# A change to a kernel

A Trainium2 kernel in raw Bass. Each change is traced through the code before it is run; then its result is given, and at the end why.

## The inputs

From the reference program:

~~~python
kernel_name = 'mk_lm_tower_d1_tok_ids256_r4_9adb26'
~~~

The reference program's inputs, by name, type and shape:

~~~text
x: int32 [32, 256]
L0_tok_a_n: float32 [50257, 64]
L0_tok_b_n: float32 [50257, 64]
L0_tok_rule_transform: float32 [100, 64, 64]
L0_tok_token_rules: int32 [50257]
L0_tok_proj_w: float32 [64, 64]
L0_tok_proj_b: float32 [64]
L0_attn_w_qkv: float32 [1536, 64]
L0_attn_w_out: float32 [64, 512]
L0_attn_b_out: float32 [64]
L0_ffn_Wg: float32 [64, 8]
L0_ffn_bg: float32 [8]
L0_ffn_W1: float32 [8, 64, 128]
L0_ffn_b1: float32 [8, 128]
L0_ffn_W2: float32 [8, 128, 64]
L0_ffn_b2: float32 [8, 64]
~~~

## The kernel

This version passes the check below. Parts that the changes do not touch are left out, as marked.

~~~python
from contextlib import ExitStack
import concourse.bass as bass
from concourse import mybir
from concourse.alu_op_type import AluOpType as ALU
F32, F16, BF16 = mybir.dt.float32, mybir.dt.float16, mybir.dt.bfloat16
I32, U32 = mybir.dt.int32, mybir.dt.uint32
ACT = mybir.ActivationFunctionType
AX = mybir.AxisListType
P = 128
EPS = 1e-5
PI = 3.141592653589793
ROUND = 12582912.0
RSQRT_SEED = 1597463007.0
NEWTON = 3
SPLIT = 16384.0
FAR, MASKED = -60000.0, 32768.0
class Steps:
    def __init__(self, eng, sem, base=0):
        self.eng, self.sem, self.base, self.n = eng, sem, base, 0
    def go(self, ins):
        ins.then_inc(self.sem, 1)
        self.n += 1
    def sync(self, alone=None):
        self.eng.wait_ge(self.sem, self.base + self.n)
        if alone is not None:
            self.eng.sem_inc(alone, 1)
    def then(self, ins, alone=None):
        self.go(ins)
        self.sync(alone)
def wait_past(eng, sem, value):
    if not isinstance(value, int) or value > 0:
        eng.wait_ge(sem, value)
def program(nc, x, tables, rule_transform, token_rules, proj_w, proj_b, w_qkv, w_out, b_out,
            wg, bg, w1, b1, w2, b2, out):
    B, S = x.shape
    V, NR = token_rules.shape[0], rule_transform.shape[0]
    D = proj_w.shape[0]
    H = w_qkv.shape[0] // (3 * D)
    E, _, HID = w1.shape
    T = B * S
    TPS = S // P
    NC = T // P
    W = 32
    SLOTS = T // W + NR
    SPT = P // W
    NG = SLOTS // SPT
    assert SLOTS % SPT == 0
    NPOS = SLOTS * W
    GB = 8
    NB_FULL, NB_REST = NG // GB, NG % GB
    NBATCH = NB_FULL + (NB_REST > 0)
    QB = GB * SPT
    SPG = 2
    TG = SPG * TPS
    NGRP = B // SPG
    GT = TG * P
    RB = 8
    CPB = 5
    with ExitStack() as ctx:
        def sb(name, shape, dt):
            return ctx.enter_context(nc.sbuf_tensor(name, shape, dt))
        def sem(name):
            return ctx.enter_context(nc.semaphore(name))
        bank = [ctx.enter_context(nc.psum_tensor(f"bank{i}", [P, 512], F32)) for i in range(8)]
        by_position = nc.dram_tensor("by_position", (NPOS, D), F32).ap()
# ... lines 66 to 71 left out
        before = sb("before", [P, P], BF16)
# ... lines 73 to 108 left out
        NH = 8
# ... lines 110 to 123 left out
        h_all = sb("h_all", [P, NC, D], F32)
# ... lines 125 to 172 left out
        NT = TG * (2 * H + 2)
        NT1, NT2 = TG * 2 * H, TG * (2 * H + 1)
        lsq = later("lsq", [P, 2, TG, D], F32)
        lsum = later("lsum", [P, 2, TG], F32)
        lssq = later("lssq", [P, 2, TG], F32)
        nt_u = later("nt_u", [P, NT], F32)
# ... lines 179 to 181 left out
        x1 = [later(f"x1_{p}", [P, TG, D], F32) for p in range(2)]
# ... lines 183 to 186 left out
        ksv = later("ksv", [P, TG, H], F32)
        xs = later("xs", [P, TG, H, D], F32)
# ... lines 189 to 193 left out
        x1_c = later("x1_c", [P, TG, D], F32)
        x2 = later("x2", [P, TG, D], F32)
        x2_16 = later("x2_16", [P, TG, 2, D], F16)
        x2_t = [later(f"x2_t{p}", [P, GT], F16) for p in range(2)]
# ... lines 198 to 204 left out
        x2m_t = [later(f"x2m_t{p}", [D + 2 * E, GT], F16) for p in range(2)]
# ... lines 206 to 239 left out
            sem("slots_mapped"), sem("mapped_ready"), [sem(f"mapped_out{p}") for p in range(2)])
        h_in = [sem(f"h_in{i}") for i in range(NGRP)]
        h_arrived = sem("h_arrived")
        ln1_steps, kvn_steps, ln2_steps, mask_steps, m_steps, h2_ready = (
            sem(n) for n in ("ln1_steps", "kvn_steps", "ln2_steps", "mask_steps", "m_steps", "h2_ready"))
        far_ready = sem("far_ready")
        hb_ready, h2_kept = sem("hb_ready"), sem("h2_kept")
        x1_turned, x1_t_ready, rs_steps = sem("x1_turned"), sem("x1_t_ready"), sem("rs_steps")
        kv_done, sq_ready, sums_ready = sem("kv_done"), sem("sq_ready"), sem("sums_ready")
        xs_ready, g_done, g_ready = sem("xs_ready"), sem("g_done"), sem("g_ready")
        t_done, t_ready, m_done, attn_done = sem("t_done"), sem("t_ready"), sem("m_done"), sem("attn_done")
        x2_turned, x2_t_ready = sem("x2_turned"), sem("x2_t_ready")
        gate_done, mask_turned, mask_t_ready = sem("gate_done"), sem("mask_turned"), sem("mask_t_ready")
        w1_done, gelu_ready, w2_done = sem("w1_done"), sem("gelu_ready"), sem("w2_done")
        y_t_ready, back_done, out_ready, out_sent = (
            sem(n) for n in ("y_t_ready", "back_done", "out_ready", "out_sent"))
        pe_waited, dve_waited, act_waited, pool_waited = (
            sem(n) for n in ("pe_waited", "dve_waited", "act_waited", "pool_waited"))
        LN_STEPS = 5 + 3
        KVN_STEPS = 2 + 1
        ANGLE_STEPS = 3
        RS_STEPS = 2 + 3 * NEWTON
        MASK_STEPS = 3 + 2 * TG + 3
        M_STEPS = 4
        halves = 2 * TG
        def tiles_of(k):
            return GB if k < NB_FULL else NB_REST
        MAPPED = sum(-(-tiles_of(k) * SPT // 8) for k in range(NBATCH))
        FIRST_REST = 2 * (NB_FULL // 2 - 1)
        def cols_by(c):
            return c + 1 + c // 2 + 1
        def at_work(i):
            return tuple(0 <= g < NGRP for g in (i, i - 1, i - 2, i - 3, i + 1, i + 2))
        block = ctx.enter_context(nc.Block())
        @block.sync
        def _(sp):
            sp.dma_start(ids[:, :].rearrange("p (b s) -> p b s", s=TPS),
                         x.rearrange("b (p s) -> p b s", s=TPS)).then_inc(ids_in, 16)
            sp.dma_start(fold[0:D, :].rearrange("d (r e) -> d r e", e=D),
                         rule_transform.rearrange("r d e -> d r e")).then_inc(fold_in, 16)
            sp.dma_start(pwb[:, 0:D], proj_w).then_inc(fold_in, 16)
            sp.dma_start(pwb[:, D:D + 1], proj_b.rearrange("(d o) -> d o", o=1)).then_inc(fold_in, 16)
            sp.dma_start(wn[:, :, :], w_qkv.rearrange("(g e) d -> e g d", e=D)).then_inc(qkv_in, 16)
            sp.dma_start(wo[:, :], w_out).then_inc(wo_in, 16)
            for half in range(2):
                sp.dma_start(w1f[half * D:(half + 1) * D, :, :],
                             w1.rearrange("e d h -> d e h")).then_inc(w1_in, 16)
            sp.dma_start(w2f[:, :, :], w2.rearrange("e h d -> h e d")).then_inc(w2_in, 16)
            for half in range(2):
                sp.dma_start(wgf[half * D:(half + 1) * D, :], wg).then_inc(small_in, 16)
            sp.wait_ge(cleared, 3)
            sp.dma_start(back_w[D + E:D + 2 * E, :], b2).then_inc(small_in, 16)
            sp.dma_start(b1t[:, :], b1).then_inc(small_in, 16)
            sp.dma_start(bg_all[:, :], bg.partition_broadcast(P)).then_inc(small_in, 16)
            sp.dma_start(bo_all[:, :], b_out.partition_broadcast(P)).then_inc(small_in, 16)
            posv = by_position[0:NB_FULL * QB * W, :].rearrange("(k q p) d -> k p q d", p=W, q=QB)
            def store(k, par):
                sp.wait_ge(mapped_ready, 4 * (k + 1))
                sp.dma_start(posv[k], mapped[par].rearrange("p (q d) -> p q d", d=D)
                             ).then_inc(mapped_out[par], 16)
            with sp.Fori(0, NB_FULL // 2) as k:
                store(2 * k, 0)
                store(2 * k + 1, 1)
            if NB_FULL % 2:
                store(NB_FULL - 1, 0)
            if NB_REST:
                sp.wait_ge(mapped_ready, MAPPED)
                sp.dma_start(by_position[NB_FULL * QB * W:NPOS, :].rearrange("(q p) d -> p q d", p=W),
                             mapped[NB_FULL % 2][:, 0:NB_REST * SPT * D].rearrange("p (q d) -> p q d", d=D)
                             ).then_inc(mapped_out[NB_FULL % 2], 16)
            outv = out.rearrange("(g q) (p s) d -> g p q (s d)", q=SPG, s=TPS)
            with sp.Fori(0, NGRP) as g:
                sp.wait_ge(out_ready, g + 1)
                sp.dma_start(outv[g], outb[:, :, :].rearrange("p (q s) d -> p q (s d)", s=TPS)
                             ).then_inc(out_sent, 16)
            sp.wait_ge(out_sent, 16 * NGRP)
        @block.gpsimd
        def _(pool):
            def triangle(c, t, base):
                c.then(pool.memset(t[:, :], 0.0))
                c.then(pool.affine_select(t[:, :], t[:, :], pattern=[[-1, P]], compare_op=ALU.is_ge,
                                          fill=1.0, base=base, channel_multiplier=1))
            def identity(c, t, off, diagonal):
                n = t.shape[1]
                c.then(pool.memset(t[:, :], off))
                c.then(pool.affine_select(t[:, :], t[:, :], pattern=[[-1, n]], compare_op=ALU.not_equal,
                                          fill=diagonal, base=0, channel_multiplier=1))
            def count(c, t, first=0):
                c.then(pool.iota(t[:, :], pattern=[[1, t.shape[1]]], base=first, channel_multiplier=0,
                                 allow_small_or_imprecise_dtypes=True))
# ... lines 330 to 378 left out
            def arrived(g):
                pool.wait_ge(h_in[g], 16 * TG)
                pool.sem_inc(h_arrived, 1)
                pool.tensor_tensor(hb_all[:, g * TG:(g + 1) * TG, :], h_all[:, g * TG:(g + 1) * TG, :],
                                   bo_all[:, :].unsqueeze(1).broadcast_to([P, TG, D]), ALU.add).then_inc(hb_ready, 1)
            for g in range(NGRP):
                for t in range(g * TG, (g + 1) * TG):
# ... lines 386 to 390 left out
            arrived(NGRP - 1)
            def keep_h2(g, par):
                pool.wait_ge(h2_ready, g + 1)
                wait_past(pool, out_sent, 16 * g)
                pool.sem_inc(pool_waited, 1)
                pool.tensor_copy(outb[:, :, :], h2[par]).then_inc(h2_kept, 1)
            keep_h2(0, 0)
            keep_h2(1, 1)
            with pool.Fori(1, NGRP // 2) as k:
                keep_h2(2 * k, 0)
                keep_h2(2 * k + 1, 1)
        @block.scalar
        def _(act):
            act.wait_ge(wc_done, 1)
            act.activation(wc[:, 0:H, :], bank[4][0:D, :].rearrange("p (h d) -> p h d", d=D), ACT.Copy).then_inc(wc_ready, 1)
            act.activation(wc[:, H:2 * H, :], bank[5][0:D, :].rearrange("p (h d) -> p h d", d=D), ACT.Copy).then_inc(wc_ready, 1)
            act.wait_ge(wot_done, 1)
            act.activation(wo_t[:, :, :], bank[7][0:D, :].rearrange("p (h d) -> p h d", d=D), ACT.Copy).then_inc(wot_ready, 1)
            act.wait_ge(fro_copied, 1)
            act.activation(fro_root[:, :], fro_all[:, :], ACT.Sqrt).then_inc(root_ready, 1)
            act.wait_ge(pq_done, 1)
            for i in range(2):
                act.activation(p_t[:, :, i * D:(i + 1) * D],
                               bank[2][:, 0:H // 2 * D].rearrange("p (h d) -> p h d", d=D), ACT.Copy).then_inc(pq_ready, 1)
            act.activation(q_w[:, :, :], bank[3][0:D, :].rearrange("p (h d) -> p h d", d=D), ACT.Copy,
                           scale=1.0 / S).then_inc(pq_ready, 1)
            with act.Fori(0, FOLD_LOOPS) as k:
                for j in range(4):
                    act.wait_ge(folded_done, 4 * k + j + 1)
                    act.activation(fold[0:D + 1, bass.ds(FOLD * (4 * k + j), FOLD)], bank[j][0:D + 1, 0:FOLD],
                                   ACT.Copy).then_inc(folded, 1)
            def trigs(k, tiles):
                lo, hi = trig[:, bass.ds(k * GB, tiles), 0, :], trig[:, bass.ds(k * GB, tiles), 1, :]
                act.wait_ge(angles_ready, k + 1)
                act.sem_inc(act_waited, 1)
                act.activation(lo, hi, ACT.Abs).then_inc(trig_ready, 1)
                act.wait_ge(trig_ready, 3 * k + 1)
                act.sem_inc(act_waited, 1)
                act.activation(hi, hi, ACT.Sin, scale=2 * PI / V).then_inc(trig_ready, 1)
                act.activation(lo, lo, ACT.Sin, scale=-2 * PI / V, bias=half_pi[:, 0:1]).then_inc(trig_ready, 1)
            def turned_evac(k, par, tiles):
                wait_past(act, slots_mapped, 4 * (k - 1))
                for j in range(2):
                    n = min(max(tiles - 4 * j, 0), 4)
                    if n:
                        act.wait_ge(feats_turned, 2 * k + j + 1)
                        act.activation(feats_t[par][0:D + 1, 4 * j * P:(4 * j + n) * P], bank[4 + j][0:D + 1, 0:n * P],
                                       ACT.Copy).then_inc(feats_t_ready, 1)
            def mapped_evac(half, par, tiles, js):
                k = 2 * half + par
                if 0 in js:
                    wait_past(act, mapped_out[par], 16 * half)
                for j in js:
                    n = min(max(tiles * SPT - 8 * j, 0), 8)
                    if n:
                        act.wait_ge(slots_mapped, 4 * k + j + 1)
                        act.activation(mapped[par][:, 8 * j * D:(8 * j + n) * D],
                                       bank[j][0:W, 0:n * D], ACT.Copy).then_inc(mapped_ready, 1)
            def batch(half, par, tiles, tiles1, tiles2):
                k = 2 * half + par
                if tiles2:
                    trigs(k + 2, tiles2)
                mapped_evac(half, par, tiles, (0, 1))
                if tiles1:
                    turned_evac(k + 1, 1 - par, tiles1)
                mapped_evac(half, par, tiles, (2, 3))
# ... lines 457 to 467 left out
            def x1_evac(g, par):
                act.wait_ge(x1_turned, g + 1)
                wait_past(act, attn_done, g - 1)
                act.activation(x1_t[par][:, :], bank[1][:, :].bitcast(F16)[:, 0:GT], ACT.Copy).then_inc(x1_t_ready, 1)
            def square(g, j):
                act.wait_ge(kv_done, halves * g + j + 1)
                wait_past(act, sums_ready, halves * g + j - 3)
                act.activation(sq[:, j % 4, :], bank[j % 2][:, :], ACT.Square).then_inc(sq_ready, 1)
            def g_evac(g):
                for s in range(SPG):
                    act.wait_ge(g_done, SPG * g + s + 1)
                    act.activation(g_sb[:, s, :], bank[2 + s][0:D, :], ACT.Copy).then_inc(g_ready, 1)
            def t_evac(g, s):
                wait_past(act, m_done, g)
                act.wait_ge(t_done, SPG * g + s + 1)
                act.activation(t_sb[:, :, s, :], bank[2 + s][:, 0:H // 2 * D].rearrange("p (h d) -> p h d", d=D),
                               ACT.Copy).then_inc(t_ready, 1)
            act.wait_ge(const_made, CONSTS)
            act.activation(w1_m[D:D + 2 * E, :, :], far[:, :, :], ACT.Copy).then_inc(far_ready, 1)
            def x2_evac(g, par):
                act.wait_ge(x2_turned, g + 1)
                wait_past(act, w1_done, E * (g - 1))
                x2_turned_16 = bank[7][:, :].bitcast(F16)
                act.activation(x2_t[par][:, :], x2_turned_16[:, 0:GT], ACT.Copy).then_inc(x2_t_ready, 1)
                act.activation(x2m_t[par][0:D, :], x2_turned_16[0:D, 0:GT], ACT.Copy).then_inc(x2_t_ready, 1)
            def mask_evac(g, par):
                act.wait_ge(mask_turned, g + 1)
                wait_past(act, back_done, g - 1)
                masks = bank[7][0:2 * E, :].bitcast(BF16)[:, 0:GT]
                act.activation(x2m_t[par][D:D + 2 * E, :], masks, ACT.Copy).then_inc(mask_t_ready, 1)
                act.activation(y_t[par][D:D + 2 * E, :], masks, ACT.Copy).then_inc(mask_t_ready, 1)
            def gelu(g, e):
                act.wait_ge(w1_done, E * g + e + 1)
                wait_past(act, w2_done, E * g + e - 1)
                act.activation(hid[:, e % 2, :], bank[4 + e % 2][:, :], ACT.Gelu, bias=b1t[:, e:e + 1],
                               scale=scale_dn[:, 2 * H + e:2 * H + e + 1]).then_inc(gelu_ready, 1)
            def y_evac(g, par):
                act.wait_ge(w2_done, E * g + E)
                wait_past(act, back_done, g - 1)
                act.activation(y_t[par][0:D, :], bank[6][0:D, :], ACT.Copy).then_inc(y_t_ready, 1)
            def step(i, par, att, mid, ffn, end, more, _):
                def squares(*js):
                    if att:
                        for j in js:
                            square(i, j)
                def gelus(*es):
                    if ffn:
                        for e in es:
                            gelu(i - 2, e)
                squares(0, 1)
                if mid:
                    t_evac(i - 1, 0)
                squares(2, 3)
                if mid:
                    t_evac(i - 1, 1)
                squares(4, 5, 6, 7)
                if ffn:
                    mask_evac(i - 2, par)
                if end:
                    for e in (5, 6, 7):
                        gelu(i - 3, e)
                gelus(0)
                if end:
                    y_evac(i - 3, 1 - par)
                gelus(1)
                if att:
                    g_evac(i)
                gelus(2)
                if mid:
                    x2_evac(i - 1, 1 - par)
                if more:
                    x1_evac(i + 1, 1 - par)
                gelus(3, 4)
            x1_evac(0, 0)
            for i in range(4):
                step(i, i % 2, *at_work(i))
# ... lines 544 to 549 left out
        def _(pe):
# ... lines 551 to 568 left out
            pe.matmul(bank[6][:, 2 * H:2 * H + E], ones_f[0:D, :], fro[:, 2 * H:2 * H + E], start=True, stop=False)
            pe.matmul(bank[6][:, 2 * H:2 * H + E], ones_f[:, :], b1sq[:, :], start=False, stop=True).then_inc(fro_done, 1)
            pe.wait_ge(wc_ready, 2)
            pe.wait_ge(wot_ready, 1)
# ... lines 573 to 616 left out
            def turn(k, tiles):
                pe.wait_ge(feats_ready, k + 1)
                wait_past(pe, feats_t_ready, 2 * k)
                for j in range(2):
                    for t in range(4 * j, min(4 * j + 4, tiles)):
                        ins = pe.transpose(bank[4 + j][0:D + 1, (t - 4 * j) * P:(t - 4 * j + 1) * P], feats[:, t, :],
                                           eye_f[:, :])
                    if 4 * j < tiles:
                        ins.then_inc(feats_turned, 1)
            def map_slots(k, par, tiles, js):
                for j in js:
# ... lines 628 to 642 left out
                    ins.then_inc(slots_mapped, 1)
            def batch(k, par, tiles, tiles1):
                map_slots(k, par, tiles, (0, 1))
                if tiles1:
                    turn(k + 1, tiles1)
                map_slots(k, par, tiles, (2, 3))
# ... lines 649 to 660 left out
            def x1_turn(g):
                pe.wait_ge(ln1_steps, LN_STEPS * (g + 1))
                wait_past(pe, sq_ready, halves * g)
                for t in range(TG):
                    ins = pe.transpose(bank[1][:, :].bitcast(F16)[:, t * P:(t + 1) * P],
                                       x1_16[:, t, :, :].rearrange("p a d -> p (a d)"), eye_16[:, :])
                ins.then_inc(x1_turned, 1)
            def kv(g, par, j):
                if j == 0:
                    pe.wait_ge(x1_t_ready, g + 1)
                wait_past(pe, sq_ready, halves * g + j - 1)
                cols = slice(j % 2 * H * D, (j % 2 + 1) * H * D)
                lhs = x1_t[par][:, j // 2 * P:(j // 2 + 1) * P]
                pe.matmul(bank[j % 2][:, :], lhs, wkv_h[:, cols], start=True, stop=False)
                pe.matmul(bank[j % 2][:, :], lhs, wkv_l[:, cols], start=False, stop=True).then_inc(kv_done, 1)
            def gram(g, par):
                wait_past(pe, m_steps, M_STEPS * g)
                wait_past(pe, h2_ready, g)
                for s in range(SPG):
                    for t in range(TPS):
                        pe.wait_ge(xs_ready, TG * g + s * TPS + t + 1)
                        ins = pe.matmul(bank[2 + s][0:D, :], x1[par][:, s * TPS + t, :],
                                        xs[:, s * TPS + t, :, :].rearrange("p h d -> p (h d)"),
                                        start=(t == 0), stop=(t == TPS - 1))
                    ins.then_inc(g_done, 1)
            def times_q(g, s):
                pe.wait_ge(g_ready, SPG * g + s + 1)
                pe.sem_inc(pe_waited, 1)
                for h in range(H):
                    ins = pe.matmul(bank[2 + s][h % 2 * D:(h % 2 + 1) * D, h // 2 * D:(h // 2 + 1) * D],
                                    g_sb[:, s, h * D:(h + 1) * D], q_w[:, h, :], start=True, stop=True)
                ins.then_inc(t_done, 1)
            def p_times(g):
                pe.wait_ge(t_ready, SPG * (g + 1))
                for h in range(H // 2):
                    ins = pe.matmul(bank[2][:, 0:SPG * D], p_t[:, h, :], t_sb[:, h, :, :].rearrange("p s d -> p (s d)"),
                                    start=(h == 0), stop=(h == H // 2 - 1))
                ins.then_inc(m_done, 1)
            def attend(g, par):
                pe.wait_ge(m_steps, M_STEPS * (g + 1))
                for t in range(TG):
                    for part in range(3):
                        ins = pe.matmul(bank[3][:, t * D:(t + 1) * D], x1_t[par][:, t * P:(t + 1) * P],
                                        m_3[:, part, t // TPS * D:(t // TPS + 1) * D], start=(part == 0), stop=(part == 2))
                ins.then_inc(attn_done, 1)
            def x2_turn(g):
                pe.wait_ge(ln2_steps, LN_STEPS * (g + 1))
                wait_past(pe, out_ready, g - 1)
                for t in range(TG):
                    ins = pe.transpose(bank[7][:, :].bitcast(F16)[:, t * P:(t + 1) * P],
                                       x2_16[:, t, :, :].rearrange("p a d -> p (a d)"), eye_16[:, :])
                ins.then_inc(x2_turned, 1)
            def gate(g, par):
                pe.wait_ge(x2_t_ready, 2 * (g + 1))
                for t in range(TG):
                    for part in range(3):
                        ins = pe.matmul(bank[7][:, t * E:(t + 1) * E], x2_t[par][:, t * P:(t + 1) * P], wg_3[:, part, :],
                                        start=(part == 0), stop=(part == 2))
                ins.then_inc(gate_done, 1)
            def mask_turn(g):
                pe.wait_ge(mask_steps, MASK_STEPS * (g + 1))
                for t in range(TG):
                    ins = pe.transpose(bank[7][0:2 * E, :].bitcast(BF16)[:, t * P:(t + 1) * P],
                                       mask[:, t, :, :].rearrange("p a e -> p (a e)"), eye_bf[:, :])
                ins.then_inc(mask_turned, 1)
            def up(g, par, e):
                if e == 0:
                    pe.wait_ge(mask_t_ready, 2 * (g + 1))
                wait_past(pe, gelu_ready, E * g + e - 1)
                o = bank[4 + e % 2][:, :]
                pe.matmul(o, w1_h[:, e, :], x2_t[par][:, :], start=True, stop=False)
                pe.matmul(o, w1_m[:, e, :], x2m_t[par][:, :], start=False, stop=True).then_inc(w1_done, 1)
            def down(g, e):
                pe.wait_ge(gelu_ready, E * g + e + 1)
                if e == 0:
                    wait_past(pe, y_t_ready, g)
                pe.matmul(bank[6][0:D, :], w2f[:, e, :], hid[:, e % 2, :], start=(e == 0), stop=(e == E - 1)
                          ).then_inc(w2_done, 1)
            def back(g, par, masks):
                pe.wait_ge(y_t_ready, g + 1)
                pe.wait_ge(mask_t_ready, 2 * masks)
                wait_past(pe, out_ready, g)
                for t in range(TG):
                    o = bank[7][:, t * D:(t + 1) * D]
                    ins = pe.matmul(o, y_t[par][:, t * P:(t + 1) * P], back_w[:, :], start=True, stop=True)
                ins.then_inc(back_done, 1)
            def step(i, par, att, mid, ffn, end, more, _):
                def kvs(*js):
                    if att:
                        for j in js:
                            kv(i, par, j)
                def expert(e):
                    if ffn:
                        up(i - 2, par, e)
                        down(i - 2, e - 1)
                kvs(0, 1)
                if mid:
                    times_q(i - 1, 0)
                kvs(2, 3)
                if mid:
                    times_q(i - 1, 1)
                kvs(4, 5, 6)
                if mid:
                    p_times(i - 1)
                kvs(7)
                if ffn:
                    mask_turn(i - 2)
                if end:
                    for e in (5, 6):
                        up(i - 3, 1 - par, e)
                        down(i - 3, e - 1)
                if mid:
                    attend(i - 1, 1 - par)
                if end:
                    up(i - 3, 1 - par, 7)
                    down(i - 3, 6)
                if ffn:
                    up(i - 2, par, 0)
                if end:
                    down(i - 3, 7)
                if ffn:
                    up(i - 2, par, 1)
                    down(i - 2, 0)
                if end:
                    back(i - 3, 1 - par, i - 1 if mid or ffn else NGRP)
                if att:
                    gram(i, par)
                expert(2)
                if mid:
                    x2_turn(i - 1)
                if more:
                    x1_turn(i + 1)
                expert(3)
                if mid:
                    gate(i - 1, 1 - par)
                expert(4)
            pe.wait_ge(const_made, CONSTS)
            pe.wait_ge(far_ready, 1)
            pe.wait_ge(weights_ready, 1)
            pe.wait_ge(mapped_ready, MAPPED)
            x1_turn(0)
            for i in range(4):
                step(i, i % 2, *at_work(i))
            with pe.Fori(2, NGRP // 2 - 1) as k:
                step(2 * k, 0, *at_work(4))
                step(2 * k + 1, 1, *at_work(4))
# ... lines 807 to 809 left out
        def _(dve):
# ... lines 811 to 830 left out
            s.then(dve.tensor_tensor(b1sq[:, :], b1t[:, :], b1t[:, :], ALU.mult))
            dve.tensor_reduce(fro[:, 2 * H:2 * H + E], t3, AX.X, ALU.add).then_inc(fro_ready, 1)
            dve.wait_ge(fro_done, 1)
            s.then(dve.tensor_scalar(fro_all[:, 0:2 * H], bank[6][:, 0:2 * H], 1e-20, None, ALU.add))
# ... lines 835 to 927 left out
            def angles(k, tiles):
                s = Steps(dve, angle_steps, ANGLE_STEPS * k)
                lo, hi = trig[:, bass.ds(k * GB, tiles), 0, :], trig[:, bass.ds(k * GB, tiles), 1, :]
                s.then(dve.tensor_tensor(lo, spos_f[:, bass.ds(k * GB, tiles)].unsqueeze(2).broadcast_to([P, tiles, D]),
                                         freq[:, :].unsqueeze(1).broadcast_to([P, tiles, D]), ALU.mult))
                s.then(dve.tensor_scalar(hi, lo, 1.0 / V, ROUND, ALU.mult, ALU.add))
                s.then(dve.tensor_scalar(hi, hi, ROUND, float(V), ALU.subtract, ALU.mult))
                assert s.n == ANGLE_STEPS
                dve.tensor_tensor(hi, lo, hi, ALU.subtract).then_inc(angles_ready, 1)
            def features(k, tiles):
                dve.wait_ge(rows_arrived, k + 1)
                dve.wait_ge(trig_ready, 3 * (k + 1))
                wait_past(dve, feats_turned, 2 * k)
                r = rows[:, bass.ds(k * GB * 2 * D, tiles * 2 * D)]
                dve.tensor_tensor(r, r, trig[:, bass.ds(k * GB, tiles), :, :].rearrange("p t a d -> p (t a d)"), ALU.mult
                                  ).then_inc(feats_steps, 1)
                dve.wait_ge(feats_steps, k + 1)
                r4 = r.rearrange("p (t a d) -> p t a d", a=2, d=D)
                dve.tensor_tensor(feats[:, 0:tiles, 0:D], r4[:, :, 0, :], r4[:, :, 1, :], ALU.add
                                  ).then_inc(feats_ready, 1)
# ... lines 948 to 959 left out
            def rsqrt(i):
                s = Steps(dve, rs_steps, RS_STEPS * i)
                u, n, y, t = nt_u[:, :], nt_i[:, :], nt_y[:, :], nt_t[:, :]
                s.then(dve.tensor_scalar(n, u.bitcast(I32), 1, None, ALU.logical_shift_right))
                s.then(dve.tensor_scalar(y.bitcast(I32), n, -1.0, RSQRT_SEED, ALU.mult, ALU.add))
                for _ in range(NEWTON):
                    s.then(dve.tensor_tensor(t, y, y, ALU.mult))
                    s.then(dve.scalar_tensor_tensor(t, t, -0.5, u, ALU.mult, ALU.mult))
                    s.then(dve.scalar_tensor_tensor(y, t, 1.5, y, ALU.add, ALU.mult))
                assert s.n == RS_STEPS
            def center_ops(s, h, which, full, col):
                s.then(dve.tensor_reduce(lsum[:, which, :], h, AX.X, ALU.add))
                s.then(dve.scalar_tensor_tensor(full, lsum[:, which, :].unsqueeze(2).broadcast_to([P, TG, D]),
                                                -1.0 / D, h, ALU.mult, ALU.add))
                s.then(dve.tensor_tensor(lsq[:, which, :, :], full, full, ALU.mult))
                s.then(dve.tensor_reduce(lssq[:, which, :], lsq[:, which, :, :], AX.X, ALU.add))
                s.then(dve.tensor_scalar(nt_u[:, col:col + TG], lssq[:, which, :], 1.0 / D, EPS, ALU.mult, ALU.add))
                assert s.n == 5
            def normals(*which):
                for s, centred, full, _, col in which:
                    s.n = 5
                    s.go(dve.tensor_tensor(full, centred, nt_y[:, col:col + TG].unsqueeze(2).broadcast_to([P, TG, D]),
                                           ALU.mult))
                for s, _, full, halves16, _ in which:
                    s.sync()
                    s.go(dve.tensor_copy(halves16[:, :, 0, :], full))
                for s, _, full, halves16, _ in which:
                    s.sync()
                    s.go(dve.tensor_tensor(halves16[:, :, 1, :], full, halves16[:, :, 0, :], ALU.subtract))
                for s, *_ in which:
                    s.sync()
                    assert s.n == LN_STEPS
            def h_of(g):
                return h_all[:, bass.ds(TG * g, TG), :]
            def ln1_center(g):
                dve.wait_ge(h_arrived, g + 1)
                center_ops(Steps(dve, ln1_steps, LN_STEPS * g), h_of(g), 0, x1_c[:, :, :], NT1)
            def ln1_of(g, par):
                wait_past(dve, g_done, SPG * (g - 1))
                wait_past(dve, x1_turned, g)
                return Steps(dve, ln1_steps, LN_STEPS * g), x1_c[:, :, :], x1[par], x1_16, NT1
            def sums(g, j):
                dve.wait_ge(sq_ready, halves * g + j + 1)
                dve.tensor_reduce(ssq[:, j // 2, j % 2 * H:(j % 2 + 1) * H],
                                  sq[:, j % 4, :].rearrange("p (h d) -> p h d", d=D), AX.X, ALU.add
                                  ).then_inc(sums_ready, 1)
            def kv_norms(g):
                s = Steps(dve, kvn_steps, KVN_STEPS * g)
                dve.wait_ge(sums_ready, halves * (g + 1))
                u = nt_u[:, 0:NT1].rearrange("p (t k) -> p t k", k=2 * H)
                s.then(dve.tensor_tensor(u, ssq[:, :, :], inv_c2[:, :].unsqueeze(1).broadcast_to([P, TG, 2 * H]), ALU.mult))
                s.then(dve.tensor_scalar(nt_u[:, 0:NT1], nt_u[:, 0:NT1], EPS, None, ALU.add))
            def scale_x(g, par):
                s = Steps(dve, kvn_steps, KVN_STEPS * g)
                s.n = 2
                y = nt_y[:, 0:NT1].rearrange("p (t a h) -> p t a h", a=2, h=H)
                s.then(dve.tensor_tensor(ksv[:, :, :], y[:, :, 0, :], y[:, :, 1, :], ALU.mult))
                assert s.n == KVN_STEPS
                wait_past(dve, g_done, SPG * g)
                for t in range(TG):
                    dve.tensor_tensor(xs[:, t, :, :], x1[par][:, t, :].unsqueeze(1).broadcast_to([P, H, D]),
                                      ksv[:, t, :].unsqueeze(2).broadcast_to([P, H, D]), ALU.mult).then_inc(xs_ready, 1)
            def split_m(g):
                s = Steps(dve, m_steps, M_STEPS * g)
                dve.wait_ge(m_done, g + 1)
                wait_past(dve, attn_done, g)
                m = bank[2][:, 0:SPG * D]
                s.then(dve.tensor_copy(m_3[:, 0, :], m))
                s.then(dve.tensor_tensor(m_r[:, :], m, m_3[:, 0, :], ALU.subtract))
                s.then(dve.tensor_copy(m_3[:, 1, :], m_r[:, :]))
                s.then(dve.tensor_tensor(m_3[:, 2, :], m_r[:, :], m_3[:, 1, :], ALU.subtract))
                assert s.n == M_STEPS
            def add_attention(g, par):
                dve.wait_ge(hb_ready, g + 1)
                wait_past(dve, h2_kept, g - 1)
                dve.wait_ge(attn_done, g + 1)
                dve.tensor_tensor(h2[par], bank[3][:, 0:TG * D].rearrange("p (t d) -> p t d", d=D),
                                  hb_all[:, bass.ds(TG * g, TG), :], ALU.add).then_inc(h2_ready, 1)
            def ln2_center(g, par):
                dve.wait_ge(h2_ready, g + 1)
                center_ops(Steps(dve, ln2_steps, LN_STEPS * g), h2[par], 1, x2[:, :, :], NT2)
            def ln2_of(g):
                wait_past(dve, x2_turned, g)
                return Steps(dve, ln2_steps, LN_STEPS * g), x2[:, :, :], x2[:, :, :], x2_16, NT2
            def choose(g):
                s = Steps(dve, mask_steps, MASK_STEPS * g)
                dve.wait_ge(gate_done, g + 1)
                wait_past(dve, mask_turned, g)
                s.then(dve.tensor_tensor(score[:, :, :], bank[7][:, 0:TG * E].rearrange("p (t e) -> p t e", e=E),
                                         bg_all[:, :].unsqueeze(1).broadcast_to([P, TG, E]), ALU.add), alone=dve_waited)
                for t in range(TG):
                    s.go(dve.max(top[:, t, :], score[:, t, :]))
                s.sync(alone=dve_waited)
                for t in range(TG):
                    s.go(dve.max_index(top_at[:, t, :], top[:, t, :], score[:, t, :]))
                s.sync()
                s.then(dve.tensor_copy(top_f[:, :, :], top_at[:, :, 0:2]))
                for n, one in enumerate((is0, is1)):
                    s.go(dve.tensor_tensor(one[:, :, :], expert_iota[:, :].unsqueeze(1).broadcast_to([P, TG, E]),
                                             top_f[:, :, n:n + 1].broadcast_to([P, TG, E]), ALU.is_equal))
                s.sync()
                s.then(dve.tensor_tensor(mask[:, :, 1, :], is0[:, :, :], is1[:, :, :], ALU.add))
                s.then(dve.tensor_scalar(mask[:, :, 0, :], mask[:, :, 1, :], -MASKED, MASKED, ALU.mult, ALU.add))
                assert s.n == MASK_STEPS
            def finish(g):
                dve.wait_ge(back_done, g + 1)
                dve.wait_ge(h2_kept, g + 1)
                dve.tensor_tensor(outb[:, :, :], bank[7][:, 0:TG * D].rearrange("p (t d) -> p t d", d=D),
                                  outb[:, :, :], ALU.add).then_inc(out_ready, 1)
            def step(i, par, att, mid, ffn, end, more, more2):
                if att:
                    for j in range(halves):
                        sums(i, j)
                    kv_norms(i)
                if mid:
                    split_m(i - 1)
                    add_attention(i - 1, 1 - par)
                    ln2_center(i - 1, 1 - par)
                if att or mid:
                    rsqrt(i + 1)
                if att:
                    scale_x(i, par)
                if end:
                    finish(i - 3)
                if mid and more:
                    normals(ln2_of(i - 1), ln1_of(i + 1, 1 - par))
                elif mid:
                    normals(ln2_of(i - 1))
                elif more:
                    normals(ln1_of(i + 1, 1 - par))
                if more2:
                    ln1_center(i + 2)
                if mid:
                    choose(i - 1)
            dve.memset(nt_u[:, :], 1.0).then_inc(cleared, 1)
            dve.wait_ge(cleared, 12)
            ln1_center(0)
            rsqrt(0)
            normals(ln1_of(0, 0))
            ln1_center(1)
            for i in range(4):
                step(i, i % 2, *at_work(i))
            with dve.Fori(2, NGRP // 2 - 1) as k:
                step(2 * k, 0, *at_work(4))
                step(2 * k + 1, 1, *at_work(4))
            for i in range(NGRP - 2, NGRP + 3):
                step(i, i % 2, *at_work(i))
CONST_FIRST = 2 + 2 + 1
CONST_SORT = 4 + 4
CONSTS = 2 + 2 + 1 + 2
FOLD = 400
FOLD_LOOPS = 4
RANK_BANKS = 13
def kernel(**inputs):
# ... lines 1114 to 1124 left out
    for name, a in laid.items():
        a = np.ascontiguousarray(a)
        arrays[f"in_{name}"] = a
        args.append(nc.dram_tensor(f"in_{name}", a.shape, mybir.dt.from_np(a.dtype), kind="ExternalInput").ap())
    shape = (*laid["x"].shape, laid["L0_tok_proj_w"].shape[0])
    out = nc.dram_tensor("out_0", shape, F32, kind="ExternalOutput").ap()
# ... lines 1131 to 1134 left out
~~~

## The check

Each version is built for the chip and then run in the instruction-level simulator with its race detector on. The run must end, and the outputs must be finite and agree with the reference within bounds. A version can fail by a data race, a semaphore race, a deadlock, NaN or inf, wrong values, a read of memory that it has not written, or a refusal by the build. The simulator fills memory that was never written with NaN and refuses most reads of bytes that still belong to an earlier tile.

## Change 1, to the kernel above

~~~diff
--- before.py
+++ after.py
@@ -240,9 +240,10 @@
             sem("slots_mapped"), sem("mapped_ready"), [sem(f"mapped_out{p}") for p in range(2)])
         h_in = [sem(f"h_in{i}") for i in range(NGRP)]
         h_arrived = sem("h_arrived")
-        ln1_steps, kvn_steps, ln2_steps, mask_steps, m_steps, h2_ready = (
-            sem(n) for n in ("ln1_steps", "kvn_steps", "ln2_steps", "mask_steps", "m_steps", "h2_ready"))
-        far_ready = sem("far_ready")
+        ln1_steps, kvn_steps, xs_second, ln2_steps, mask_steps, m_steps, h2_ready = (
+            sem(n) for n in ("ln1_steps", "kvn_steps", "xs_second", "ln2_steps", "mask_steps", "m_steps", "h2_ready"))
+        pool_steps = sem("pool_steps")
+        far_ready, x2m_t_ready = sem("far_ready"), sem("x2m_t_ready")
         hb_ready, h2_kept = sem("hb_ready"), sem("h2_kept")
         x1_turned, x1_t_ready, rs_steps = sem("x1_turned"), sem("x1_t_ready"), sem("rs_steps")
         kv_done, sq_ready, sums_ready = sem("kv_done"), sem("sq_ready"), sem("sums_ready")
@@ -255,7 +256,11 @@
             sem(n) for n in ("y_t_ready", "back_done", "out_ready", "out_sent"))
         pe_waited, dve_waited, act_waited, pool_waited = (
             sem(n) for n in ("pe_waited", "dve_waited", "act_waited", "pool_waited"))
-        LN_STEPS = 5 + 3
+        CENTER_STEPS = 6
+        LN_STEPS = CENTER_STEPS + 3
+        HALVES = [D >> k for k in range(1, D.bit_length())]
+        POOL_STEPS = 2 * len(HALVES) + 3
+        POOL_JOINS = 2
         KVN_STEPS = 2 + 1
         ANGLE_STEPS = 3
         RS_STEPS = 2 + 3 * NEWTON
@@ -271,6 +276,21 @@
         def at_work(i):
             return tuple(0 <= g < NGRP for g in (i, i - 1, i - 2, i - 3, i + 1, i + 2))
         block = ctx.enter_context(nc.Block())
+        def h_of(g):
+            return h_all[:, bass.ds(TG * g, TG), :]
+        def center_ops(s, h, which, full, col):
+            e = s.eng
+            s.then(e.tensor_reduce(lsum[:, which, :], h, AX.X, ALU.add))
+            s.then(e.tensor_scalar(lsum[:, which, :], lsum[:, which, :], 1.0 / D, None, ALU.mult))
+            s.then(e.tensor_tensor(full, h, lsum[:, which, :].unsqueeze(2).broadcast_to([P, TG, D]), ALU.subtract))
+            s.then(e.tensor_tensor(lsq[:, which, :, :], full, full, ALU.mult))
+            s.then(e.tensor_reduce(lssq[:, which, :], lsq[:, which, :, :], AX.X, ALU.add))
+            s.then(e.tensor_scalar(nt_u[:, col:col + TG], lssq[:, which, :], 1.0 / D, EPS, ALU.mult, ALU.add))
+            assert s.n == CENTER_STEPS
+        def scale_tiles(e, done, par, tiles):
+            for t in tiles:
+                e.tensor_tensor(xs[:, t, :, :], x1[par][:, t, :].unsqueeze(1).broadcast_to([P, H, D]),
+                                ksv[:, t, :].unsqueeze(2).broadcast_to([P, H, D]), ALU.mult).then_inc(done, 1)
         @block.sync
         def _(sp):
             sp.dma_start(ids[:, :].rearrange("p (b s) -> p b s", s=TPS),
@@ -394,11 +414,47 @@
                 wait_past(pool, out_sent, 16 * g)
                 pool.sem_inc(pool_waited, 1)
                 pool.tensor_copy(outb[:, :, :], h2[par]).then_inc(h2_kept, 1)
-            keep_h2(0, 0)
-            keep_h2(1, 1)
-            with pool.Fori(1, NGRP // 2) as k:
-                keep_h2(2 * k, 0)
-                keep_h2(2 * k + 1, 1)
+            def scale_second(g, par):
+                pool.wait_ge(kvn_steps, KVN_STEPS * (g + 1))
+                wait_past(pool, g_done, SPG * g)
+                scale_tiles(pool, xs_second, par, range(TPS, TG))
+            def ln1_center(g):
+                s = Steps(pool, pool_steps, POOL_STEPS * (g - POOL_JOINS - 2))
+                pool.wait_ge(ln1_steps, LN_STEPS * g)
+                pool.sem_inc(pool_waited, 1)
+                h, part = h_of(g), lsq[:, 0, :, :]
+                def halve(of, n):
+                    s.then(pool.tensor_tensor(part[:, :, 0:n], of[:, :, 0:n], of[:, :, n:2 * n], ALU.add),
+                           alone=pool_waited)
+                halve(h, D // 2)
+                for n in HALVES[1:]:
+                    halve(part, n)
+                s.then(pool.tensor_scalar(lsum[:, 0, :], part[:, :, 0:1].rearrange("p t o -> p (t o)"), 1.0 / D, None,
+                                          ALU.mult), alone=pool_waited)
+                s.then(pool.tensor_tensor(x1_c[:, :, :], h, lsum[:, 0, :].unsqueeze(2).broadcast_to([P, TG, D]),
+                                          ALU.subtract), alone=pool_waited)
+                s.then(pool.tensor_tensor(part, x1_c[:, :, :], x1_c[:, :, :], ALU.mult), alone=pool_waited)
+                for n in HALVES:
+                    halve(part, n)
+                assert s.n == POOL_STEPS
+                pool.tensor_scalar(nt_u[:, NT1:NT1 + TG], part[:, :, 0:1].rearrange("p t o -> p (t o)"), 1.0 / D, EPS,
+                                   ALU.mult, ALU.add).then_inc(ln1_steps, CENTER_STEPS)
+            def step(i, par, att, mid, ffn, end, more, more2):
+                if mid:
+                    keep_h2(i - 1, 1 - par)
+                if att:
+                    scale_second(i, par)
+                if more2:
+                    ln1_center(i + 2)
+            for i in range(1, POOL_JOINS):
+                keep_h2(i - 1, 1 - i % 2)
+            for i in range(POOL_JOINS, 4):
+                step(i, i % 2, *at_work(i))
+            with pool.Fori(2, NGRP // 2 - 1) as k:
+                step(2 * k, 0, *at_work(4))
+                step(2 * k + 1, 1, *at_work(4))
+            for i in range(NGRP - 2, NGRP + 1):
+                step(i, i % 2, *at_work(i))
         @block.scalar
         def _(act):
             act.wait_ge(wc_done, 1)
@@ -487,9 +543,10 @@
             def x2_evac(g, par):
                 act.wait_ge(x2_turned, g + 1)
                 wait_past(act, w1_done, E * (g - 1))
-                x2_turned_16 = bank[7][:, :].bitcast(F16)
-                act.activation(x2_t[par][:, :], x2_turned_16[:, 0:GT], ACT.Copy).then_inc(x2_t_ready, 1)
-                act.activation(x2m_t[par][0:D, :], x2_turned_16[0:D, 0:GT], ACT.Copy).then_inc(x2_t_ready, 1)
+                act.activation(x2_t[par][:, :], bank[7][:, :].bitcast(F16)[:, 0:GT], ACT.Copy).then_inc(x2_t_ready, 1)
+            def x2m_copy(g, par):
+                act.wait_ge(x2_t_ready, g + 1)
+                act.activation(x2m_t[par][0:D, :], x2_t[par][0:D, :], ACT.Copy).then_inc(x2m_t_ready, 1)
             def mask_evac(g, par):
                 act.wait_ge(mask_turned, g + 1)
                 wait_past(act, back_done, g - 1)
@@ -537,6 +594,8 @@
                     x2_evac(i - 1, 1 - par)
                 if more:
                     x1_evac(i + 1, 1 - par)
+                if mid:
+                    x2m_copy(i - 1, 1 - par)
                 gelus(3, 4)
             x1_evac(0, 0)
             for i in range(4):
@@ -673,12 +732,17 @@
                 lhs = x1_t[par][:, j // 2 * P:(j // 2 + 1) * P]
                 pe.matmul(bank[j % 2][:, :], lhs, wkv_h[:, cols], start=True, stop=False)
                 pe.matmul(bank[j % 2][:, :], lhs, wkv_l[:, cols], start=False, stop=True).then_inc(kv_done, 1)
-            def gram(g, par):
+            def gram(g, par, in_front):
                 wait_past(pe, m_steps, M_STEPS * g)
                 wait_past(pe, h2_ready, g)
                 for s in range(SPG):
                     for t in range(TPS):
-                        pe.wait_ge(xs_ready, TG * g + s * TPS + t + 1)
+                        if in_front:
+                            pe.wait_ge(xs_ready, TG * g + s * TPS + t + 1)
+                        elif s == 0:
+                            pe.wait_ge(xs_ready, TPS * (g + POOL_JOINS) + t + 1)
+                        else:
+                            pe.wait_ge(xs_second, TPS * (g - POOL_JOINS) + t + 1)
                         ins = pe.matmul(bank[2 + s][0:D, :], x1[par][:, s * TPS + t, :],
                                         xs[:, s * TPS + t, :, :].rearrange("p h d -> p (h d)"),
                                         start=(t == 0), stop=(t == TPS - 1))
@@ -711,7 +775,7 @@
                                        x2_16[:, t, :, :].rearrange("p a d -> p (a d)"), eye_16[:, :])
                 ins.then_inc(x2_turned, 1)
             def gate(g, par):
-                pe.wait_ge(x2_t_ready, 2 * (g + 1))
+                pe.wait_ge(x2_t_ready, g + 1)
                 for t in range(TG):
                     for part in range(3):
                         ins = pe.matmul(bank[7][:, t * E:(t + 1) * E], x2_t[par][:, t * P:(t + 1) * P], wg_3[:, part, :],
@@ -725,6 +789,7 @@
                 ins.then_inc(mask_turned, 1)
             def up(g, par, e):
                 if e == 0:
+                    pe.wait_ge(x2m_t_ready, g + 1)
                     pe.wait_ge(mask_t_ready, 2 * (g + 1))
                 wait_past(pe, gelu_ready, E * g + e - 1)
                 o = bank[4 + e % 2][:, :]
@@ -744,7 +809,7 @@
                     o = bank[7][:, t * D:(t + 1) * D]
                     ins = pe.matmul(o, y_t[par][:, t * P:(t + 1) * P], back_w[:, :], start=True, stop=True)
                 ins.then_inc(back_done, 1)
-            def step(i, par, att, mid, ffn, end, more, _):
+            def step(i, par, att, mid, ffn, end, more, _, in_front=False):
                 def kvs(*js):
                     if att:
                         for j in js:
@@ -784,15 +849,18 @@
                 if end:
                     back(i - 3, 1 - par, i - 1 if mid or ffn else NGRP)
                 if att:
-                    gram(i, par)
+                    gram(i, par, in_front)
                 expert(2)
                 if mid:
                     x2_turn(i - 1)
                 if more:
                     x1_turn(i + 1)
-                expert(3)
+                if ffn:
+                    up(i - 2, par, 3)
                 if mid:
                     gate(i - 1, 1 - par)
+                if ffn:
+                    down(i - 2, 2)
                 expert(4)
             pe.wait_ge(const_made, CONSTS)
             pe.wait_ge(far_ready, 1)
@@ -800,7 +868,7 @@
             pe.wait_ge(mapped_ready, MAPPED)
             x1_turn(0)
             for i in range(4):
-                step(i, i % 2, *at_work(i))
+                step(i, i % 2, *at_work(i), in_front=i < POOL_JOINS)
             with pe.Fori(2, NGRP // 2 - 1) as k:
                 step(2 * k, 0, *at_work(4))
                 step(2 * k + 1, 1, *at_work(4))
@@ -967,17 +1035,9 @@
                     s.then(dve.scalar_tensor_tensor(t, t, -0.5, u, ALU.mult, ALU.mult))
                     s.then(dve.scalar_tensor_tensor(y, t, 1.5, y, ALU.add, ALU.mult))
                 assert s.n == RS_STEPS
-            def center_ops(s, h, which, full, col):
-                s.then(dve.tensor_reduce(lsum[:, which, :], h, AX.X, ALU.add))
-                s.then(dve.scalar_tensor_tensor(full, lsum[:, which, :].unsqueeze(2).broadcast_to([P, TG, D]),
-                                                -1.0 / D, h, ALU.mult, ALU.add))
-                s.then(dve.tensor_tensor(lsq[:, which, :, :], full, full, ALU.mult))
-                s.then(dve.tensor_reduce(lssq[:, which, :], lsq[:, which, :, :], AX.X, ALU.add))
-                s.then(dve.tensor_scalar(nt_u[:, col:col + TG], lssq[:, which, :], 1.0 / D, EPS, ALU.mult, ALU.add))
-                assert s.n == 5
             def normals(*which):
                 for s, centred, full, _, col in which:
-                    s.n = 5
+                    s.n = CENTER_STEPS
                     s.go(dve.tensor_tensor(full, centred, nt_y[:, col:col + TG].unsqueeze(2).broadcast_to([P, TG, D]),
                                            ALU.mult))
                 for s, _, full, halves16, _ in which:
@@ -989,8 +1049,6 @@
                 for s, *_ in which:
                     s.sync()
                     assert s.n == LN_STEPS
-            def h_of(g):
-                return h_all[:, bass.ds(TG * g, TG), :]
             def ln1_center(g):
                 dve.wait_ge(h_arrived, g + 1)
                 center_ops(Steps(dve, ln1_steps, LN_STEPS * g), h_of(g), 0, x1_c[:, :, :], NT1)
@@ -1009,16 +1067,14 @@
                 u = nt_u[:, 0:NT1].rearrange("p (t k) -> p t k", k=2 * H)
                 s.then(dve.tensor_tensor(u, ssq[:, :, :], inv_c2[:, :].unsqueeze(1).broadcast_to([P, TG, 2 * H]), ALU.mult))
                 s.then(dve.tensor_scalar(nt_u[:, 0:NT1], nt_u[:, 0:NT1], EPS, None, ALU.add))
-            def scale_x(g, par):
+            def scale_x(g, par, all_tiles):
                 s = Steps(dve, kvn_steps, KVN_STEPS * g)
                 s.n = 2
                 y = nt_y[:, 0:NT1].rearrange("p (t a h) -> p t a h", a=2, h=H)
+                wait_past(dve, g_done, SPG * g)
                 s.then(dve.tensor_tensor(ksv[:, :, :], y[:, :, 0, :], y[:, :, 1, :], ALU.mult))
                 assert s.n == KVN_STEPS
-                wait_past(dve, g_done, SPG * g)
-                for t in range(TG):
-                    dve.tensor_tensor(xs[:, t, :, :], x1[par][:, t, :].unsqueeze(1).broadcast_to([P, H, D]),
-                                      ksv[:, t, :].unsqueeze(2).broadcast_to([P, H, D]), ALU.mult).then_inc(xs_ready, 1)
+                scale_tiles(dve, xs_ready, par, range(TG) if all_tiles else range(TPS))
             def split_m(g):
                 s = Steps(dve, m_steps, M_STEPS * g)
                 dve.wait_ge(m_done, g + 1)
@@ -1066,7 +1122,7 @@
                 dve.wait_ge(h2_kept, g + 1)
                 dve.tensor_tensor(outb[:, :, :], bank[7][:, 0:TG * D].rearrange("p (t d) -> p t d", d=D),
                                   outb[:, :, :], ALU.add).then_inc(out_ready, 1)
-            def step(i, par, att, mid, ffn, end, more, more2):
+            def step(i, par, att, mid, ffn, end, more, more2, in_front=False):
                 if att:
                     for j in range(halves):
                         sums(i, j)
@@ -1075,10 +1131,12 @@
                     split_m(i - 1)
                     add_attention(i - 1, 1 - par)
                     ln2_center(i - 1, 1 - par)
+                if more:
+                    dve.wait_ge(ln1_steps, LN_STEPS * (i + 1) + CENTER_STEPS)
                 if att or mid:
                     rsqrt(i + 1)
                 if att:
-                    scale_x(i, par)
+                    scale_x(i, par, in_front)
                 if end:
                     finish(i - 3)
                 if mid and more:
@@ -1087,7 +1145,7 @@
                     normals(ln2_of(i - 1))
                 elif more:
                     normals(ln1_of(i + 1, 1 - par))
-                if more2:
+                if more2 and in_front:
                     ln1_center(i + 2)
                 if mid:
                     choose(i - 1)
@@ -1098,7 +1156,7 @@
             normals(ln1_of(0, 0))
             ln1_center(1)
             for i in range(4):
-                step(i, i % 2, *at_work(i))
+                step(i, i % 2, *at_work(i), in_front=i < POOL_JOINS)
             with dve.Fori(2, NGRP // 2 - 1) as k:
                 step(2 * k, 0, *at_work(4))
                 step(2 * k + 1, 1, *at_work(4))
~~~

### Trace

1. The hunks, in order.
- Semaphores `xs_second`, `pool_steps` and `x2m_t_ready` are added.
- `LN_STEPS` goes from 8 to 9. `CENTER_STEPS` = 6, `HALVES`, `POOL_STEPS` and `POOL_JOINS` = 2 are new.
- `h_of` and `center_ops` become shared, and `scale_tiles` is new. The centring is rewritten as six ops on `lsum`, `lsq`, `nt_u`.
- Pool: the `keep_h2` sequence becomes a `step` that also holds `scale_second` (`xs`, `x1`, `ksv`) and `ln1_center` (`h_all`, `lsq[:,0]`, `lsum[:,0]`, `x1_c`, `nt_u`).
- Scalar: the `x2m_t` copy leaves `x2_evac` (bank 7) and becomes `x2m_copy`, reading `x2_t`.
- PE: `gram` takes new counts, `gate` waits for g+1, `up` waits on `x2m_t_ready`, and `gate` moves between up 3 and down 2.
- Vector: `scale_x` covers half the tiles from group 2 on. A wait on `ln1_steps` precedes `rsqrt`. `ln1_center` runs only in steps 0 and 1.

2. `ln1_steps` values. Group g owns 9g to 9g+9. Vector centres groups 0 and 1 before the loop, and groups 2 and 3 in steps 0 and 1 (`if more2 and in_front: ln1_center(i + 2)`). The new wait `LN_STEPS * (i + 1) + CENTER_STEPS` is 15 at step 0 (own group 1 centring), 24 at step 1 (group 2, centred in step 0) and 33 at step 2 (group 3, centred in step 1). All three are met by Vector's own earlier work. At step 3 it is 42, the centring of group 4, which only Pool performs. Pool waits `LN_STEPS * g` = 36 and its last instruction adds 6. No other engine increments between 36 and 42, so no wait can be met by a mixture.

3. Are Pool's centring buffers free once 36 is reached? 36 follows all of Vector's `normals` for group 3 in step 2, so the last reads of `x1_c` and `nt_u[:, NT1:...]` are complete. Vector's own use of `lsq[:,0]` and `lsum[:,0]` ended in step 1. `ln2_center` uses index 1 and `kv_norms` writes columns 0:NT1, which are disjoint. `pool_steps` starts at base `POOL_STEPS * (4 - 4)` = 0 and each op is waited for. That wait also answers the Trainium skill's "GPSIMD Engine Reference" warning that consecutive Pool instructions are no barrier between cores. The operands are in SBUF, so Pool may touch them.

4. `xs` counts. Groups 0 and 1 give `xs_ready` 2·TG = 4·TPS. For g=2, `TPS * (g + POOL_JOINS) + t + 1` starts at 4·TPS+1, and `xs_second` starts at 1. Both agree with the producers. For g=4 they are 6·TPS+1 and 2·TPS+1, again right. `ksv` is rewritten only after the moved `wait_past(dve, g_done, SPG * g)`, and `g_done` for the previous group follows Pool's `xs_second` increments. `x1[par]` is rewritten by `ln1_of(g+2)` after g_done 2(g+1), which covers Pool's reads as well.

5. Scalar and PE. `x2m_copy(g)` waits `x2_t_ready` g+1 and writes rows 0:D of `x2m_t[par]`. The earlier readers, group g-2's up matmuls, are behind `w1_done` E(g-1), waited in `x2_evac`. `up(g, ., 0)` waits `x2m_t_ready` g+1. `x2_evac(g+2)` waits `w1_done` E(g+1), which implies the copy of g had read `x2_t`. Bank 7: `gate` overwrites it after `x2_t_ready` g+1, and now only one activation reads the bank, so the count fits.

6. Reordered PE: up 3 needs `gelu_ready` 8g+2, `gate` needs `x2_evac`, and down 2 needs gelu 2. Scalar runs gelu 2, `x2_evac`, `x1_evac`, `x2m_copy`, then gelu 3, whose `w2_done` 8g+2 comes from expert(2). `x1_evac` needs `x1_turn`, issued before up 3. No cycle arises here.

7. Pool's queue against Vector's queue. Pool's first trips:
- `for i in range(1, POOL_JOINS)`: i=1 gives `keep_h2(0, 0)`, which waits `h2_ready` 1 and no `out_sent`.
- `step(2, 0, ...)`: mid is true, so `keep_h2(1, 1)` comes first, then `scale_second(2, 0)`, then `ln1_center(4)`.

Can `keep_h2(1, 1)` finish before Vector's step 3 needs group 4? It waits `h2_ready` 2, met by `add_attention(1)` in Vector's step 2, and then `wait_past(pool, out_sent, 16 * g)` = 16. `out_sent` rises by 16 when SP stores group 0, after `sp.wait_ge(out_ready, g + 1)` = 1. `out_ready` is incremented only by `finish`, and `finish(i - 3)` with `end` first true at i=3 makes `finish(0)` part of Vector's step 3.

8. Vector's step 3, in order: sums and `kv_norms(3)`; `split_m(2)`, `add_attention(2)` (`h2_kept` ≥ 1, met), `ln2_center(2)`; then `if more: dve.wait_ge(ln1_steps, LN_STEPS * (i + 1) + CENTER_STEPS)` = 42; then `rsqrt(4)`, `scale_x(3)`, and only then `finish(0)`.

The wait for 42 needs Pool's `ln1_center(4)`, behind `keep_h2(1, 1)` in Pool's stream. `keep_h2(1, 1)` needs `out_sent` 16, which needs `finish(0)`, behind the wait for 42. The ring is closed: Vector, Pool, SP, Vector.

9. Is there an escape? `more` at i=3 is `0 <= 4 < NGRP`. The loop layout (four steps, `Fori(2, NGRP // 2 - 1)`, then from NGRP-2) runs each group once only for an even NGRP of at least 8, so `more` holds. After step 2's normals `ln1_steps` stands at 36, and neither Scalar nor PE increments it in the printed lines. Before the change Pool's `keep_h2(1, 1)` waited on `out_sent` too, but Vector's step 3 asked of Pool only `h2_kept` 1, so `finish(0)` could run. `scale_second(2, 0)` is stuck behind it as well, so PE's `gram(2)` stops at `xs_second` ≥ 1 in its step 2.

10. That last point shows an even earlier stop. PE's `gram(2)` is in PE step 2 before `x1_turn(3)`, so `x1_evac(3)` and `kv(3, ...)` never run, and Vector's step 3 already halts in `sums(3, 0)` on `sq_ready`. This corrects step 8: Vector stops before reaching the wait for 42. The ring there is Pool `keep_h2(1, 1)`, SP, Vector `finish(0)`, PE `kv(3)`, PE `gram(2)`, Pool `scale_second(2, 0)`. Both rings lead through `out_sent` 16 and neither depends on timing.

11. Weighing. No race was found in the new accesses up to that point, and the new shapes and operands look legal. `then_inc(ln1_steps, CENTER_STEPS)` adds 6 from a compute instruction. The Trainium skill's overview says compute semaphores step by 1, which leaves a small chance of a refusal. Parts of `kernel` and `later` are left out but do not touch the ring. The circular wait is certain on every schedule, so the forecast is a hang with Pool held at `keep_h2(1, 1)`.

Verdict before the run: it deadlocks (chance of passing: 3 in 100).

### Result

The version deadlocked.

~~~text
DeadlockException: Deadlock detected!
simulate(): machine quiescent with 30 timeline(s) still parked — deadlock:
  core 0 I-1753: parked on SemWait { wait: SyncWait { sync_type: semaphore, id: 213, ant_name: Some("g_done"), wait_mode: sem_ge_imm, wait_value: Some(6), wait_reg: None }, receive_overhead_ns: 8 }
  core 0 I-4983: parked on SemWait { wait: SyncWait { sync_type: semaphore, id: 196, ant_name: Some("xs_second"), wait_mode: sem_ge_imm, wait_value: Some(1), wait_reg: None }, receive_overhead_ns: 29 }
  core 0 I-7099: parked on SemWait { wait: SyncWait { sync_type: semaphore, id: 221, ant_name: Some("gate_done"), wait_mode: sem_ge_imm, wait_value: Some(2), wait_reg: None }, receive_overhead_ns: 11 }
[cut]
~~~

## Trying a fix

Step 10 found the ring. `xs_second` 1 is `gram(2)`; `gate_done` 2 stops Vector sooner, at `choose(1)`; `g_done` 6 needs `gram(2)` finished; the rest is cut. Step 7's `keep_h2` must follow both `scale_second` and `ln1_center`, since `finish(0)` needs both.

~~~diff
--- before.py
+++ after.py
@@ -441,10 +441,10 @@
                                    ALU.mult, ALU.add).then_inc(ln1_steps, CENTER_STEPS)
             def step(i, par, att, mid, ffn, end, more, more2):
-                if mid:
-                    keep_h2(i - 1, 1 - par)
                 if att:
                     scale_second(i, par)
                 if more2:
                     ln1_center(i + 2)
+                if mid:
+                    keep_h2(i - 1, 1 - par)
             for i in range(1, POOL_JOINS):
                 keep_h2(i - 1, 1 - i % 2)
~~~

`keep_h2(i - 1)` needs `finish(i - 2)` in Vector's step i+1. That step's centring now precedes it on Pool, and `back(i - 2)` precedes `gram(i + 1)` on PE, so no ring remains. `finish(i - 1)` and `add_attention(i + 1)` still wait for `h2_kept` i. Counts are unchanged. A race or refusal in the new Pool work, never reached before, or an alias in left-out lines is the remaining risk. Chance of passing: 86 in 100.

The patched version passed the check.

The run confirms that putting `keep_h2` last in Pool's `step` cures the ring, and that no race or refusal stood behind it; the patched version was not run on a chip. From group 1 on, the copy needs a store that follows `finish` in Vector's next step, and that `finish` already depends on the scaling and centring now placed before the copy, so the move adds no order that was not needed. Pool's scaling and centring, the new counts and the reordered PE work all stay. The run does not test those hunks one by one.

## Why change 1 failed

An in-order stream may not wait on work that depends on its own later instructions. The rule comes from the code: each engine waits by semaphore value and runs its block in order. Before the change only later `keep_h2` copies stood behind `keep_h2(1, 1)`, and `finish(0)` depends on none of them, since Vector scaled all tiles and did all the centring. A chip would hang as well, since the ring holds by the semaphore values and the order of each stream alone; not run.

The trace in hindsight. The forecast was right. Step 7 decided it, by tracing `keep_h2(1, 1)` through `out_sent` 16 to `finish(0)`, and step 9 added that `gram(2)` starves on `xs_second`.

Step 8 has Vector in step 3 reaching the wait for 42. Step 10 withdraws that but says "Vector's step 3 already halts in `sums(3, 0)` on `sq_ready`". That is false: Vector stops one step earlier, in `choose(1)`, because `gate(1)` follows `gram(2)` on PE. The ring's essential links, Pool, SP, `finish(0)` and `gram(2)`, are right.

Step 9 says that before the change Vector's step 3 "asked of Pool only `h2_kept` 1". It also asked for `hb_ready` 3, in `add_attention(2)`, and `h_arrived` 6, in `ln1_center(5)`. Both come from `arrived`, which Pool finishes before its first `keep_h2`, so the step's conclusion stands.

Step 11's doubt about a build refusal of `then_inc(ln1_steps, CENTER_STEPS)` is settled: the failing version was built and simulated, and the patched version, which keeps the line, passed.

To carry over. When work that other engines need is added to a queue behind an older wait, follow that wait to its producer and check that the producer does not itself depend on the added work.
